# A change to a kernel

A Trainium2 kernel in raw Bass. Each change is traced through the code before it is run; then its result is given, and at the end why.

## The inputs

From the reference program:

~~~python
kernel_name = 'mk_decoder_postln_d2_seqx_r8_660d67'
~~~

The reference program's inputs, by name, type and shape:

~~~text
x: float32 [4, 256, 256]
ctx_512: float32 [4, 256, 64]
L0_attn_Wq: float32 [256, 256]
L0_attn_Wk: float32 [64, 256]
L0_attn_Wv: float32 [64, 256]
L0_attn_memory: float32 [64, 64]
L0_attn_memory_norm: float32 [64, 1]
L0_attn_memory_weight: float32 [1]
L0_xattn_Wq: float32 [64, 64]
L0_xattn_Wk: float32 [64, 64]
L0_xattn_gamma_raw: float32 []
L0_ffn_w_gate: float32 [256, 8]
L0_ffn_wi_0: float32 [8, 256, 128]
L0_ffn_wi_1: float32 [8, 256, 128]
L0_ffn_wo: float32 [8, 128, 256]
L1_attn_rms1_w: float32 [256]
L1_attn_rms2_w: float32 [256]
L1_attn_Wq: float32 [256, 1536]
L1_attn_Wk: float32 [256, 1536]
L1_attn_Wv: float32 [256, 3072]
L1_attn_Wa: float32 [256, 32]
L1_attn_Wb: float32 [256, 32]
L1_attn_Wg: float32 [256, 3072]
L1_attn_dt_bias: float32 [32]
L1_attn_A_log: float32 [32]
L1_attn_conv_q_w: float32 [1536, 4]
L1_attn_conv_k_w: float32 [1536, 4]
L1_attn_conv_v_w: float32 [3072, 4]
L1_attn_gnorm_w: float32 [96]
L1_attn_Wo: float32 [3072, 256]
L1_attn_W1: float32 [256, 704]
L1_attn_W3: float32 [256, 704]
L1_attn_W2: float32 [704, 256]
L1_xattn_Wq: float32 [256, 256]
L1_xattn_Wkv_expand: float32 [512, 64]
L1_xattn_Wout: float32 [256, 256]
L1_ffn_router_w: float32 [8, 256]
L1_ffn_shared_gate: float32 [176, 256]
L1_ffn_shared_up: float32 [176, 256]
L1_ffn_shared_down: float32 [256, 176]
L1_ffn_w_gate: float32 [8, 176, 256]
L1_ffn_w_up: float32 [8, 176, 256]
L1_ffn_w_down: float32 [8, 256, 176]
~~~

## The kernel

This version passes the check below. Parts that the changes do not touch are left out, as marked.

~~~python
import numpy as np
import concourse.bass as bass
from concourse import mybir
from contextlib import ExitStack
F32 = mybir.dt.float32
BF16 = mybir.dt.bfloat16
ALU = mybir.AluOpType
ACT = mybir.ActivationFunctionType
AX = mybir.AxisListType
P = 128
B, S, D = 4, 256, 256
N = B * S
NT = N // P
ST = S // P
DC = D // P
DCTX = 64
LN_EPS = 1e-5
class Steps:
    def __init__(self, eng, sem, passed):
        self.eng, self.sem, self.passed, self.base, self.k = eng, sem, passed, 0, 0
    def done(self, ins):
        ins.then_inc(self.sem, 1)
        self.k += 1
    def wait(self, alone=False, behind=0):
        self.eng.wait_ge(self.sem, self.base + self.k - behind)
        if alone:
            self.eng.sem_inc(self.passed, 1)
    def enter(self, i, per):
        self.before, self.per = self.base + self.k, per
# ... lines 30 to 33 left out
def build(nc, A, out, stages=6, start=0):
    ctx = ExitStack()
    with ctx:
# ... lines 37 to 43 left out
        arena = sb("arena", [P, ARENA])
        arena_at = [0]
        def wk(name, shape, dt=F32):
            n = int(np.prod(shape[1:]))
            words = -(-n // (2 if dt == BF16 else 1))
            words += words % 2
            ap = arena[0:shape[0], arena_at[0]:arena_at[0] + words]
            arena_at[0] += words
            assert arena_at[0] <= ARENA, (name, arena_at[0])
            ap = (ap.bitcast(BF16) if dt == BF16 else ap)[:, 0:n]
            dims = " ".join(f"d{i}" for i in range(1, len(shape)))
            return ap.rearrange(f"p ({dims}) -> p {dims}", **{f"d{i}": shape[i] for i in range(1, len(shape))})
        ps = ctx.enter_context(nc.psum_tensor("ps", [P, 8, 512], F32))
        bank = [ps[:, i, :] for i in range(8)]
# ... lines 58 to 60 left out
        res = sb("res", [P, NT, D])
# ... lines 62 to 79 left out
        def layer_norm_dve(dve, layer):
# ... lines 81 to 89 left out
            dve.tensor_scalar(rstd[:, :], mv[:, :, 1], LN_EPS, None, ALU.add).then_inc(var_ready, 1)
# ... lines 91 to 109 left out
        def store_xT_act(act, turn, reorder):
            n = 0
            for half in range(2):
                for c in range(DC):
# ... lines 114 to 119 left out
                    act.activation(dst, src, ACT.Copy).then_inc(xT_ready, 1)
# ... lines 121 to 405 left out
        def attn0_act(act):
# ... lines 407 to 409 left out
            def store_q(t):
                act.wait_ge(a0_proj, PROJ[f"q{t}"])
                act.activation(a0_qtok[:, t, :], bank[6][:, 0:QW], ACT.Copy).then_inc(a0_act_stored, 1)
# ... lines 413 to 438 left out
            def queries(x):
# ... lines 440 to 442 left out
                act.activation(a0_qm[:, x % 2, :], bank[SB + q_slot[x] % TB][:, 0:S], ACT.Copy).then_inc(a0_probs, 1)
            def ctx_sigmoids():
                act.wait_ge(x1_loaded, 32)
                act.activation(x1_g[:, 1:2], x1_g[:, 0:1], ACT.Sigmoid).then_inc(x1_gamma, 1)
                act.wait_ge(x1_sim_ready, B)
                act.activation(x1_sig[:, :, :, :].rearrange("p b a n -> p (b a n)"),
                               x1_sim[:, :, :, :].rearrange("p b a n -> p (b a n)"), ACT.Sigmoid).then_inc(x1_sig_ready, 1)
            def adjacency_T(b):
                act.wait_ge(a0_scores_T, a_slot[b] + 1)
                act.wait_ge(x1_gamma, 2)
                act.activation(x1_sim[:, b, :, :].rearrange("p a n -> p (a n)"), bank[SB + a_slot[b] % TB][:, :],
                               ACT.Copy, scale=x1_g[:, 2:3]).then_inc(a0_probs, 1)
            for h in range(STEPS0):
                if h == 2:
                    ctx_sigmoids()
                for x in outputs_at(h):
# ... lines 459 to 461 left out
                    act.activation(a0_oT[:, :], bank[7][:, 0:S], ACT.Copy).then_inc(a0_oT_ready, 1)
# ... lines 463 to 469 left out
        def attn0_pool(pool):
# ... lines 471 to 479 left out
            def add_adjacency(b):
                both, flat = x1_sim[:, b, :, :], "p a n -> p (a n)"
                pool.wait_ge(a0_probs, a_slot[b] + 1)
                pool.tensor_tensor(x1_sig[:, b, :, :].rearrange(flat), x1_sig[:, b, :, :].rearrange(flat),
                                   x1_g[:, 2:3].to_broadcast([P, ST * S]), ALU.mult).then_inc(x1_scaled, 1)
                pool.wait_ge(x1_scaled, b + 1)
                pool.tensor_tensor(both.rearrange(flat), both.rearrange(flat), x1_sig[:, b, :, :].rearrange(flat),
                                   ALU.add).then_inc(x1_summed, 1)
# ... lines 488 to 499 left out
        def attn0_dve(dve):
# ... lines 501 to 508 left out
            def store_qk(b, at):
# ... lines 510 to 512 left out
                dve.tensor_copy(x1_qk[:, b % 2, :], bank[at][0:DCTX, :]).then_inc(x1_qk_ready, 1)
# ... lines 514 to 528 left out
            def drop_top(n):
                top, src = top_of(n)
                if n % ROUNDS == ROUNDS - 1:
                    dve.sem_inc(x1_steps, 1)
# ... lines 533 to 590 left out
            def elu():
# ... lines 592 to 594 left out
                dve.tensor_tensor(a0_elu[:, :, :], a0_elu[:, :, :], a0_neg[:, :, :], ALU.add).then_inc(a0_elu_ready, 1)
# ... lines 596 to 618 left out
            for h in range(STEPS0):
# ... lines 620 to 643 left out
                if h == 3:
                    dve.wait_ge(x1_gamma, 1)
                    dve.tensor_scalar(x1_g[:, 2:3], x1_g[:, 1:2], 0.5, None, ALU.mult)
                    dve.tensor_scalar(x1_g[:, 3:4], x1_g[:, 1:2], -1.0, 2.0, ALU.mult, ALU.add).then_inc(x1_gamma, 1)
# ... lines 648 to 660 left out
        E, DFF = 8, 128
# ... lines 662 to 669 left out
        def choose_two_dve(dve):
# ... lines 671 to 681 left out
            dve.sem_inc(rt_shifted, 1)
# ... lines 683 to 729 left out
        def moe0_stream(sp):
            with sp.Fori(0, E // 2) as e2:
                for i in range(2):
# ... lines 733 to 738 left out
                    sp.dma_start(m2_wo[i][:, :].unsqueeze(1),
                                 A["m2_wo"].rearrange("e p n -> p e n")[:, bass.ds(e, 1), :]).then_inc(m2_w[i], 16)
        def moe0_pe(pe):
            pe.sem_inc(m2_down, 8)
# ... lines 743 to 749 left out
            with pe.Fori(0, E // 2) as e2:
                for i in range(2):
                    e = e2 * 2 + i
                    def up(half):
                        pe.wait_ge(m2_hidden, e * 2 + half + 1)
                        for j in range(2):
                            for c in range(DC):
                                ins = pe.matmul(bank[2 * half + j][:, :], m2_wi[j][i][:, c, :],
                                                x_T[:, c, half * 512:(half + 1) * 512],
                                                start=(c == 0), stop=(c == DC - 1))
                        ins.then_inc(m2_up, 1)
                    def down(half):
                        pe.wait_ge(m2_hidden, e * 2 + half + 3)
                        for pair in range(2):
                            pe.wait_ge(m2_added, e * 4 + half * 2 + pair + 1)
                            for j in range(2):
                                ins = pe.matmul(bank[4 + 2 * half + pair][:, j * D:(j + 1) * D],
                                                m2_hid[half][:, (2 * pair + j) * P:(2 * pair + j + 1) * P],
                                                m2_wo[i][:, :], start=True, stop=True)
                            ins.then_inc(m2_down, 1)
# ... lines 770 to 781 left out
        def moe0_dve(dve):
            st = chains["dve"]
            dve.sem_inc(m2_hidden, 2)
            dve.sem_inc(m2_added, 4)
# ... lines 786 to 807 left out
            dve.wait_ge(m2_added, E * 4 + 4)
# ... lines 809 to 915 left out
        def at(name, i):
            n, per = nth[name]
            return i * per + n
        def after(eng, name, i):
            if 0 <= i < NI:
                eng.wait_ge(G[name], at(name, i))
# ... lines 922 to 940 left out
        def rms_act(act, time, src):
# ... lines 942 to 953 left out
            for half in range(2):
                for c in range(DC):
# ... lines 956 to 961 left out
                    act.activation(dst, src_, ACT.Copy, scale=g3_rms[:, time, c:c + 1]).then_inc(rms_T, 1)
        def rms_dve(dve, time, src):
            st = chains["dve"]
            dve.wait_ge(rms_sum, NT * (time + 1))
            dve.tensor_scalar(g3_ms[:, :], g3_ms[:, :], 1.0 / D, 1e-5, ALU.mult, ALU.add).then_inc(rms_ms, 1)
# ... lines 967 to 1029 left out
        def gdn_pe(pe):
# ... lines 1031 to 1300 left out
            for n in range(2 * FC):
                ic, half = n // 2, n % 2
# ... lines 1303 to 1311 left out
            for t in range(NT):
                for ic in range(FC):
                    w_ = min(P, FF - ic * P)
                    ins = pe.matmul(bank[4 + t // 2][:, (t % 2) * D:(t % 2 + 1) * D],
                                    f3_hid[0:w_, ic, t * P:(t + 1) * P], f3_w2[0:w_, ic, :],
                                    start=(ic == 0), stop=(ic == FC - 1))
# ... lines 1318 to 1322 left out
        def gdn_act(act):
# ... lines 1324 to 1338 left out
            for s in range(NI + 2):
# ... lines 1340 to 1342 left out
                def spread(name, x, y, m, w):
                    after(act, "p" + name[1:], i)
                    p = bank_of("p" + name[1:], i)[:, :].rearrange("p (b t) -> p b t", b=NB)
                    act.activation(x[:, m, :, PAD:], p, ACT.Copy)
                    act.activation(y[:, m, :, :], p, ACT.Copy, scale=g3_cw[:, hg, w + m, CS - 1:CS]).then_inc(G[name], 1)
# ... lines 1348 to 1352 left out
                def decays(x):
# ... lines 1354 to 1356 left out
                    act.activation(DX[:, 8 * x:8 * x + 8, :].rearrange("p u n -> p (u n)"), bank_of(f"L{x}", i)[:, :],
                                   ACT.Exp).then_inc(G[f"D{x}"], 1)
# ... lines 1359 to 1373 left out
                def lower_right():
                    after(act, "Y", j)
                    for b in range(NB):
                        o = slice(CK * b + BLK, CK * b + CK)
                        ins = act.activation(Y2[o, :, :].rearrange("p u n -> p (u n)"), bank[0][o, :], ACT.Copy)
                    ins.then_inc(G["Y2"], 1)
                def lower_left():
                    after(act, "Z", j)
                    after(act, "TTd", j)
                    for b in range(NB):
                        e = slice(CK * b, CK * b + BLK)
                        ins = act.activation(TTf[e, :, BLK:CK], bank[1][e, :].rearrange("p (u n) -> p u n", u=U), ACT.Copy,
                                             scale=-1.0)
                    ins.then_inc(G["TTf"], 1)
                def first_state():
                    after(act, "s0", j)
                    act.activation(St[:, :, :, :].rearrange("p b m v -> p b (m v)"), ps[:, 0:2, 0:2 * DV], ACT.Copy)\
                        .then_inc(G["S0"], 1)
                def evict(src, name, dst):
                    after(act, src, j)
                    p = bank[2] if src[0] == "d" else bank[3]
                    act.activation(dst.rearrange("p h v -> p (h v)"), p[:, 0:GV], ACT.Copy).then_inc(G[name], 1)
                def gate(c):
                    after(act, f"g{c}", j)
                    act.activation(gt[:, c * HG:(c + 1) * HG, :].rearrange("p h v -> p (h v)"),
                                   bank_of(f"g{c}", j)[:, 0:GV], ACT.Silu).then_inc(G[f"gs{c}"], 1)
                def evict_oT(c):
                    after(act, f"oT{c}", k)
                    act.activation(oT[:, c, :, :].rearrange("p m n -> p (m n)"), bank_of(f"oT{c}", k)[:, 0:GV], ACT.Copy)\
# ... lines 1403 to 1406 left out
                def keys(x):
# ... lines 1408 to 1411 left out
                    act.activation(kd[i % 2][:, 8 * x:8 * x + 8, :].rearrange("p u d -> p (u d)"),
                                   bank_of(f"tkk{x}", i)[:, :], ACT.Copy).then_inc(G[f"kd{x}"], 1)
# ... lines 1414 to 1448 left out
                if back:
                    lower_left()
                    after(act, "og1", j - 1)
                    gate(0)
                    after(act, "o2", j - 1)
                    evict("d0", "dl0", dl[:, 0, :, :])
# ... lines 1455 to 1460 left out
                if back:
                    gate(1)
# ... lines 1463 to 1468 left out
                if back:
                    after(act, "o3", j - 1)
                    evict("d1", "dl1", dl[:, 1, :, :])
# ... lines 1472 to 1474 left out
                if back:
                    gate(3)
                if outp:
                    evict_oT(1)
                if back:
                    after(act, "sx", j - 1)
                    after(act, "og1", j - 1)
                    evict("o0", "X0", X[:, 0:HG, :])
                if front:
                    queries(0)
                if back:
                    after(act, "o0", j)
                    evict("d2", "dl2", dl[:, 0, :, :])
                if outp:
                    evict_oT(2)
                if back:
                    gate(2)
                    after(act, "o1", j)
                    evict("d3", "dl3", dl[:, 1, :, :])
# ... lines 1494 to 1496 left out
            rms_act(act, 1, res)
# ... lines 1498 to 1503 left out
        def gdn_pool(pool):
# ... lines 1505 to 1507 left out
            pool.tensor_copy(x_tok[:, :, :], res[:, :, :]).then_inc(x_moved, 1)
# ... lines 1509 to 1512 left out
            pool.sem_inc(g3_cleared, 1)
            def decays(i):
                hg, bp = i // 2, i % 2
                after(pool, "L0", i - 1)
                pool.tensor_tensor(gM[:, :, :].rearrange("p (c h) n -> p c h n", h=HG),
                                   tabs[:, 0, NC * bp:NC * bp + NC, HG * hg:HG * hg + HG].unsqueeze(3)
                                   .to_broadcast([P, NC, HG, CK]),
                                   uptoc[:, :].unsqueeze(1).unsqueeze(1).to_broadcast([P, NC, HG, CK]), ALU.mult)\
# ... lines 1521 to 1523 left out
            for s in range(NI + 2):
                i, j, k = s, s - 1, s - 2
                front, back, outp = i < NI, 0 <= j < NI, 0 <= k < NI
                def decay_state(c):
                    hg, bp = j // 2, j % 2
                    after(pool, "S0" if c == 1 else "Sa1", j)
                    pool.tensor_tensor(Sd[:, :, :, :], St[:, :, :, :],
                                       egB[:, :, NC * bp + c, 2 * hg:2 * hg + 2].unsqueeze(3)
                                       .to_broadcast([P, NB, 2, DV]), ALU.mult).then_inc(G[f"Sd{c}"], 1)
# ... lines 1533 to 1540 left out
                def mask_decays():
                    after(pool, "D0", i)
                    pool.tensor_tensor(DX[:, :, :], DX[:, :, :], uptoc[:, :].unsqueeze(1).to_broadcast([P, U, CK]),
                                       ALU.mult).then_inc(G["Dm"], 1)
                def diagonal_blocks():
                    after(pool, "t3", j)
                    after(pool, "d3", j - 1)
                    pool.tensor_tensor(TTf[:, :, :].rearrange("p u (e n) -> p u e n", e=2),
                                       W_c[:, :, :].unsqueeze(2).to_broadcast([P, U, 2, BLK]),
                                       halves[:, :, :].unsqueeze(1).to_broadcast([P, U, 2, BLK]), ALU.mult)\
                        .then_inc(G["TTd"], 1)
                def scale_decays():
                    after(pool, "cc", i)
                    after(pool, "Dm", i)
                    pool.tensor_tensor(DX[:, :, :], DX[:, :, :], cc[:, :].unsqueeze(2).to_broadcast([P, U, CK]),
                                       ALU.mult).then_inc(G["DX"], 1)
                def scale_keys():
                    after(pool, "cc", i)
                    after(pool, "kd1", i)
                    pool.tensor_tensor(kd[i % 2][:, :, :], kd[i % 2][:, :, :],
                                       cd[:, :].unsqueeze(2).to_broadcast([P, U, KP]), ALU.mult).then_inc(G["kdc"], 1)
                def weigh_gates():
                    after(pool, "gs2", j)
                    pool.tensor_tensor(gt[:, :, :], gt[:, :, :], g3_gn[:, :].unsqueeze(1).to_broadcast([P, U, DV]),
                                       ALU.mult).then_inc(G["gtw"], 1)
                def pairs():
# ... lines 1567 to 1569 left out
                    for q in range(4):
                        r = slice(BLK * q, BLK * q + BLK)
                        st_.done(pool.tensor_tensor(W_c[r, :, :], Am[r, :, q % 2 * BLK:(q % 2 + 1) * BLK],
                                                    minus_pairs[r, :].unsqueeze(1).to_broadcast([BLK, U, BLK]), ALU.mult))
                    st_.wait()
                    pool.tensor_tensor(W_c[:, :, :], W_c[:, :, :], ident_blk[:, :].unsqueeze(1).to_broadcast([P, U, BLK]),
                                       ALU.add).then_inc(G["T1"], 1)
# ... lines 1577 to 1601 left out
        def gdn_dve(dve):
# ... lines 1603 to 1609 left out
            st_.done(dve.tensor_tensor(g3_t1[:, :, :], ab[:, :, 0:H],
                                       g3_bias[:, 0, :].unsqueeze(1).to_broadcast([P, NT, H]), ALU.add))
# ... lines 1612 to 1614 left out
            st_.done(dve.tensor_scalar(tabs[:, 1, :, :], tabs[:, 1, :, :], 1.0, None, ALU.add))
            dve.wait_ge(t3_exp, 3)
            dve.tensor_scalar(g3_t2[:, :, :], g3_t2[:, :, :], 1.0, None, ALU.add).then_inc(t3_one, 1)
# ... lines 1618 to 1621 left out
            st_.done(dve.scalar_tensor_tensor(g3_t1[:, :, :], g3_t1[:, :, :], 0.0, g3_t2[:, :, :], ALU.max, ALU.add))
            st_.wait()
            dve.tensor_tensor(tabs[:, 0, :, :], g3_t1[:, :, :], g3_bias[:, 1, :].unsqueeze(1).to_broadcast([P, NT, H]),
# ... lines 1625 to 1628 left out
            for s in range(NI + 2):
                i, j, k = s, s - 1, s - 2
                front, back, outp = i < NI, 0 <= j < NI, 0 <= k < NI
                def conv(name, x, y, w, m, tap):
                    after(dve, f"c{name}{m}{tap - 1}" if tap else f"x{name}{m}", i)
                    dve.scalar_tensor_tensor(y[:, m, :, :], x[:, m, :, tap:tap + S], g3_cw[:, i // 2, w + m, tap:tap + 1],
                                             y[:, m, :, :], ALU.mult, ALU.add).then_inc(G[f"c{name}{m}{tap}"], 1)
# ... lines 1636 to 1641 left out
                def out_means():
                    after(dve, "sx", k)
                    after(dve, "og", k - 1)
                    st_.done(dve.tensor_reduce(ms[:, :], sx[:, :, :], AX.X, ALU.add))
                    st_.wait()
                    dve.scalar_tensor_tensor(ms[:, :], ms[:, :], 1.0 / DV, ssq[k % 2][:, :], ALU.mult, ALU.add)\
                        .then_inc(G["ms"], 1)
                def normalise():
                    after(dve, "og1", k)
                    after(dve, "rs", k)
                    dve.tensor_tensor(og[:, :, :], og[:, :, :], ms[:, :].unsqueeze(2).to_broadcast([P, U, DV]), ALU.mult)\
                        .then_inc(G["og"], 1)
                def key_factors():
# ... lines 1655 to 1658 left out
                    st_.done(dve.tensor_reduce(ssk[:, :], sqk[:, :, :], AX.X, ALU.add))
                    st_.wait()
                    st_.done(dve.tensor_scalar(ssk[:, :], ssk[:, :], 1e-6, None, ALU.add))
# ... lines 1662 to 1671 left out
                def query_factors():
                    after(dve, "sqq0", i)
                    after(dve, "ms", i - 2)
                    st_.done(dve.tensor_reduce(ssq[i % 2][:, :], sqq[:, :, :], AX.X, ALU.add))
                    st_.wait()
                    dve.tensor_scalar(ssq[i % 2][:, :], ssq[i % 2][:, :], 1e-6, 1e-5 * DK, ALU.add, ALU.mult)\
# ... lines 1678 to 1682 left out
                def mask(n):
                    after(dve, f"y{n}", j)
                    dve.tensor_tensor(Yc[:, :, :], bank[0][:, 0:U * 16].rearrange("p (u n) -> p u n", u=U),
                                      y_mask[:, n, :].unsqueeze(1).to_broadcast([P, U, 16]), ALU.mult)\
# ... lines 1687 to 1697 left out
                def values(c):
# ... lines 1699 to 1702 left out
                    dve.tensor_tensor(R[:, c * HG:(c + 1) * HG, :],
                                      bank_of(f"tv{c}", j)[:, 0:GV].rearrange("p (h v) -> p h v", h=HG),
                                      irk[:, c * HG:(c + 1) * HG].unsqueeze(2).to_broadcast([P, HG, DV]), ALU.mult)\
# ... lines 1706 to 1710 left out
                def growth(c):
                    hg, bp = j // 2, j % 2
                    return tabs[:, 2, NC * bp + c, HG * hg:HG * hg + HG].rearrange("p (m hh) -> p hh m", hh=2)\
                        .unsqueeze(3).to_broadcast([P, 2, 2, DV])
# ... lines 1715 to 1725 left out
                def add_state(c):
# ... lines 1727 to 1729 left out
                    dve.tensor_tensor(St[:, :, :, :].rearrange("p b m v -> p b (m v)"),
                                      Sd[:, :, :, :].rearrange("p b m v -> p b (m v)"), ps[:, 0:2, 0:2 * DV], ALU.add)\
                        .then_inc(G[f"Sa{c}"], 1)
                def add_output(c):
# ... lines 1734 to 1736 left out
                    dve.tensor_tensor(Xc, Xc, bank[3][:, 0:GV].rearrange("p (h v) -> p h v", h=HG), ALU.add)\
# ... lines 1738 to 1757 left out
                def add_result(x):
                    after(dve, f"ou{x}", k)
                    t = NC * (k % 2) + 2 * x
                    if k >= 2:
                        after(dve, f"res{x}", k - 2)
                    dst = res[:, t:t + 2, :].rearrange("p t n -> p (t n)")
                    dve.tensor_tensor(dst, dst, bank_of(f"ou{x}", k)[:, :], ALU.add).then_inc(G[f"res{x}"], 1)
# ... lines 1765 to 1854 left out
            rms_dve(dve, 1, res)
            dve.wait_ge(rms_tok, 2 * NT)
            for half in range(2):
                st_.done(dve.tensor_tensor(x_tok[:, 4 * half:4 * half + 4, :], x_tok[:, 4 * half:4 * half + 4, :],
                                           res[:, 4 * half:4 * half + 4, :], ALU.add))
            for n in range(2 * FC):
                ic, half = n // 2, n % 2
                w_ = min(P, FF - ic * P)
                dve.wait_ge(f3_silu, n + 1)
                dve.tensor_tensor(f3_hid[0:w_, ic, half * 512:(half + 1) * 512], f3_act[n % 2][0:w_, :],
                                  bank[2 * (n % 2) + 1][0:w_, :], ALU.mult).then_inc(f3_hidden, 1)
            st_.wait()
            for n in range(4):
                dve.wait_ge(f3_down, n + 1)
                ins = dve.tensor_tensor(res[:, 2 * n:2 * n + 2, :].rearrange("p t n -> p (t n)"), bank[4 + n][:, :],
                                        x_tok[:, 2 * n:2 * n + 2, :].rearrange("p t n -> p (t n)"), ALU.add)
            st_.done(ins)
            st_.wait()
        def constants3_pool(pool):
# ... lines 1874 to 1903 left out
            pool.sem_inc(g3_masks, 1)
        arena_at[0] = 0
        XH, XD = 16, D // 16
# ... lines 1907 to 1912 left out
        x4_wq = sb("x4_wq", [P, DC, D])
        x4_wk = sb("x4_wk", [DCTX, XG * P])
        x4_wv = sb("x4_wv", [DCTX, D])
        x4_wo = sb("x4_wo", [P, DC, D])
# ... lines 1917 to 1971 left out
        def xattn1_pe(pe):
# ... lines 1973 to 1977 left out
            for n in range(4):
                pe.wait_ge(x4_dve_stored if n % 2 else x4_act_stored, n // 2 + 1)
                for t in (2 * n, 2 * n + 1):
                    for c in range(DC):
                        ins = pe.matmul(bank[n][:, (t % 2) * D:(t % 2 + 1) * D], x_T[:, c, t * P:(t + 1) * P],
                                        x4_wq[:, c, :], start=(c == 0), stop=(c == DC - 1))
                ins.then_inc(x4_proj, 1)
            for n in range(4):
                pe.wait_ge(x4_dve_stored if n % 2 else x4_act_stored, n // 2 + 3)
                for t in (2 * n, 2 * n + 1):
                    ins = pe.matmul(bank[4 + n][:, (t % 2) * D:(t % 2 + 1) * D], ctx_T[:, t * P:(t + 1) * P],
# ... lines 1989 to 2076 left out
            for t in range(NT):
                pe.wait_ge(x4_of_ready, 2 * (t // 4) + 2)
                for c in range(DC):
                    ins = pe.matmul(bank[4 + t // 2][:, (t % 2) * D:(t % 2 + 1) * D], x4_of[:, c, t * P:(t + 1) * P],
# ... lines 2081 to 2085 left out
        def xattn1_act(act):
# ... lines 2087 to 2092 left out
            for n in range(0, 4, 2):
                act.wait_ge(x4_proj, 8 + n + 1)
                act.activation(x4_qtok[:, 2 * n:2 * n + 2, :].rearrange("p t (h d) -> p t h d", d=XR)[:, :, :, 0:XD],
                               bank[n][:, :].rearrange("p (t h d) -> p t h d", t=2, d=XD), ACT.Copy)\
                    .then_inc(x4_act_stored, 1)
            for n in range(0, 4, 2):
                act.wait_ge(x4_proj, 12 + n + 1)
                act.activation(x4_vx[:, 2 * n:2 * n + 2, :, 0:XD],
                               bank[4 + n][:, :].rearrange("p (t h d) -> p t h d", t=2, h=XH), ACT.Copy)\
                    .then_inc(x4_act_stored, 1)
            for n in range(0, 8, 2):
                act.wait_ge(x4_proj, 16 + n + 1)
                act.activation(x4_qA[:, n % 4, n // 4 * 512:(n // 4 + 1) * 512], bank[n][:, :], ACT.Copy)\
                    .then_inc(x4_act_stored, 1)
            for h in range(STEPS4):
                for x in chunk4(h - XLAG - 2):
# ... lines 2109 to 2111 left out
                    act.activation(x4_oT[:, :], bank[7][:, 0:S], ACT.Copy).then_inc(x4_oT_ready, 1)
                for x in chunk4(h - 1):
# ... lines 2114 to 2116 left out
                    act.activation(x4_qm[:, x % 3, :], bank[XB + q4_slot[x] % XTB][:, 0:S], ACT.Copy)\
# ... lines 2118 to 2125 left out
            for n in range(4):
                act.wait_ge(x4_of_blocks, n + 1)
                act.activation(x4_of[:, n % 2, (n // 2) * 512:(n // 2 + 1) * 512]
                               .rearrange("p (k b t) -> p b k t", k=4, b=2),
                               bank[n][:, :].rearrange("p (b k t) -> p b k t", k=4, b=2), ACT.Copy)\
# ... lines 2131 to 2138 left out
        def xattn1_dve(dve):
            st = chains["dve"]
            dve.wait_ge(x4_causal, 1)
            for n in range(1, 8, 2):
                dve.wait_ge(x4_proj, n + 1)
                dve.tensor_scalar(x4_km[:, n // 2, n % 2 * 512:(n % 2 + 1) * 512], bank[n][:, :], x4_kone[:, 1:2],
                                  x4_kone[:, 0:1], ALU.mult, ALU.add).then_inc(x4_dve_stored, 1)
# ... lines 2146 to 2167 left out
            def norm(x):
# ... lines 2169 to 2175 left out
                dve.tensor_tensor(x4_o[:, b * ST:(b + 1) * ST, XG * c:XG * c + XG, :], o[:, :, :, 0:XD],
                                  x4_ri[:, x % 2, :, :].unsqueeze(3).to_broadcast([P, ST, XG, XD]), ALU.mult)\
# ... lines 2178 to 2180 left out
                    row_max(u)
                for x in chunk4(h - XLAG - 2):
                    norm(x)
            for n in range(4):
                dve.wait_ge(x4_result, n + 1)
                ins = dve.tensor_tensor(res[:, 2 * n:2 * n + 2, :].rearrange("p t n -> p (t n)"), bank[4 + n][:, :],
                                        x_tok[:, 2 * n:2 * n + 2, :].rearrange("p t n -> p (t n)"), ALU.add)
            st.done(ins)
            st.wait()
        arena_at[0] = 0
        IW = 176
        IC = 2
        IP = IW // IC
        m5_router = sb("m5_router", [P, DC, E])
        m5_sh = sb("m5_sh", [P, 2, DC, IW])
        m5_shd = sb("m5_shd", [IP, IC, D])
        m5_words = 2 * 2 * DC * IW + 2 * IC * D + E * DC * IW + E * IC * D // 2
        arena_at[0] = ARENA - 2 * DC * FF - m5_words
        m5_stage = [wk(f"m5_stage{i}", [P, 2, DC, IW]) for i in range(2)]
        m5_staged = [wk(f"m5_staged{i}", [IP, IC, D]) for i in range(2)]
        m5_gu = wk("m5_gu", [P, E, 2 * DC * IW], BF16)
        m5_dn = wk("m5_dn", [IP, E, IC * D], BF16)
# ... lines 2203 to 2209 stand in the diff
        m5_geb = [wk(f"m5_geb{i}", [IP, 512], BF16) for i in range(2)]
        m5_ueb = [wk(f"m5_ueb{i}", [IP, 512], BF16) for i in range(2)]
        m5_sgb = [wk(f"m5_sgb{i}", [IP, 512], BF16) for i in range(2)]
# ... lines 2213 to 2218 stand in the diff
        m5_xT_ready = sem("m5_xT_ready")
        m5_logits = sem("m5_logits")
        m5_logits_read = sem("m5_logits_read")
        m5_s_up = sem("m5_s_up")
        m5_s_sig = sem("m5_s_sig")
        m5_s_hid = sem("m5_s_hid")
        m5_s_down = sem("m5_s_down")
        m5_s_added = sem("m5_s_added")
        m5_up = sem("m5_up")
        m5_ge = sem("m5_ge")
        m5_sg = sem("m5_sg")
        m5_ue = sem("m5_ue")
        m5_he = sem("m5_he")
        m5_down = sem("m5_down")
        m5_de = sem("m5_de")
        m5_mul = sem("m5_mul")
        m5_acc = sem("m5_acc")
        def moe1_sync(sp):
            for dst, src in ((m5_router[:, :, :], A["m5_routerT"].rearrange("(c p) n -> p c n", p=P)),
                             (m5_sh[:, 0, :, :], A["m5_sgT"].rearrange("(c p) n -> p c n", p=P)),
                             (m5_sh[:, 1, :, :], A["m5_suT"].rearrange("(c p) n -> p c n", p=P)),
                             (m5_shd[:, :, :], A["m5_sdT"].rearrange("(c p) n -> p c n", p=IP))):
                sp.dma_start(dst, src).then_inc(m5_loaded, 16)
        def moe1_stream(sp):
            with sp.Fori(0, E // 2) as e2:
                for i in range(2):
                    e = e2 * 2 + i
                    sp.wait_ge(m5_cast, e + 1)
                    for j, name in enumerate(("m5_wgT", "m5_wuT")):
                        sp.dma_start(m5_stage[i][:, j, :, :].unsqueeze(1),
                                     A[name].rearrange("e (c p) n -> p e c n", p=P)[:, bass.ds(e, 1), :, :])\
                            .then_inc(m5_arrived[i], 16)
                    sp.dma_start(m5_staged[i][:, :, :].unsqueeze(1),
                                 A["m5_wdT"].rearrange("e (c p) n -> p e c n", p=IP)[:, bass.ds(e, 1), :, :])\
                        .then_inc(m5_arrived[i], 16)
        def moe1_cast_pool(pool):
            pool.sem_inc(m5_cast, 2)
            with pool.Fori(0, E // 2) as e2:
                for i in range(2):
                    e = e2 * 2 + i
                    pool.wait_ge(m5_arrived[i], (e2 + 1) * 48)
                    pool.sem_inc(pool_passed, 1)
                    pool.tensor_copy(m5_gu[:, bass.ds(e, 1), :].rearrange("p a n -> p (a n)"),
                                     m5_stage[i][:, :, :, :].rearrange("p j c n -> p (j c n)"))
                    pool.tensor_copy(m5_dn[:, bass.ds(e, 1), :].rearrange("p a n -> p (a n)"),
                                     m5_staged[i][:, :, :].rearrange("p c n -> p (c n)")).then_inc(m5_cast, 1)
        def moe1_pe(pe):
            pe.wait_ge(m5_loaded, 64)
            for t in range(NT):
                for c in range(DC):
                    ins = pe.matmul(bank[4][:, t * E:(t + 1) * E], x_T[:, c, t * P:(t + 1) * P], m5_router[:, c, :],
                                    start=(c == 0), stop=(c == DC - 1))
            ins.then_inc(m5_logits, 1)
            for u in range(4):
                half, ic = u // 2, u % 2
                if u >= 2:
                    pe.wait_ge(m5_s_hid, u - 1)
                for j in range(2):
                    for c in range(DC):
                        ins = pe.matmul(bank[2 * (u % 2) + j][0:IP, :], m5_sh[:, j, c, ic * IP:(ic + 1) * IP],
                                        x_T[:, c, half * 512:(half + 1) * 512], start=(c == 0), stop=(c == DC - 1))
                ins.then_inc(m5_s_up, 1)
            pe.wait_ge(m5_logits_read, 1)
            for q in range(4):
                half = q // 2
                pe.wait_ge(m5_s_hid, 2 * half + 2)
                for j in range(2):
                    t = 2 * (q % 2) + j
                    for ic in range(IC):
# ... lines 2288 to 2320 stand in the diff
            for u in range(4):
                if u >= 2:
# ... lines 2323 to 2341 stand in the diff
            dve.tensor_copy(rt_logits[:, :, :].rearrange("p t e -> p (t e)"), bank[4][:, 0:NT * E])\
                .then_inc(m5_logits_read, 1)
            dve.wait_ge(m5_logits_read, 1)
# ... lines 2345 to 2352 stand in the diff
                dve.tensor_tensor(m5_hid[half][:, ic, :], m5_sig[u % 2][:, :], bank[2 * (u % 2) + 1][0:IP, :],
                                  ALU.mult).then_inc(m5_s_hid, 1)
            for q in range(4):
                dve.wait_ge(m5_s_down, q + 1)
                dve.scalar_tensor_tensor(res[:, 2 * q:2 * q + 2, :].rearrange("p t n -> p (t n)"),
# ... lines 2358 to 2392 stand in the diff
            st.wait()
            pool.affine_select(ident[:, :], ident[:, :], pattern=[[-1, P]], compare_op=ALU.not_equal, fill=1.0,
                               base=0, channel_multiplier=1).then_inc(consts_ready, 1)
            st.done(pool.memset(a0_kscale[:, :], SCALE0))
            st.done(pool.memset(a0_kone[:, :], 0.0))
            st.wait()
            for g in range(NQ):
                r = slice(GR * g, GR * g + GR)
                st.done(pool.affine_select(a0_kscale[r, :], a0_kscale[r, :], pattern=[[-DH, HC]], compare_op=ALU.is_ge,
                                           fill=0.0, base=0, channel_multiplier=1))
                st.done(pool.affine_select(a0_kone[r, :], a0_kone[r, :], pattern=[[-1, HC]], compare_op=ALU.not_equal,
                                           fill=1.0, base=-HC * DH, channel_multiplier=1))
            st.wait()
            for g in range(NQ):
                r = slice(GR * g, GR * g + GR)
                st.done(pool.affine_select(a0_kscale[r, :], a0_kscale[r, :], pattern=[[DH, HC]], compare_op=ALU.is_ge,
                                           fill=0.0, base=DH - 1, channel_multiplier=-1))
            st.wait()
            pool.sem_inc(a0_masks, 1)
        def constants4_pool(pool):
            st = chains["pool"]
            st.done(pool.memset(causal_f[:, :, :], 0.0))
            st.done(pool.memset(x4_kone[:, 0:1], 0.0))
# ... lines 2416 to 2431 left out
            for at in (0, S):
                st.done(pool.tensor_copy(causal_bf[:, at:at + P], causal_f[:, 0, :]))
                st.done(pool.tensor_copy(causalT_bf[:, at:at + P], causal_f[:, 1, :]))
            st.wait()
            pool.sem_inc(x4_causal, 1)
# ... lines 2437 to 2483 left out
        def _(dve):
            chains["dve"] = Steps(dve, dve_steps, dve_passed)
            dve.wait_ge(x_loaded, 32)
            dve.sem_inc(ln_done, NT)
# ... lines 2488 to 2499 left out
def layouts(inputs):
    a = {k: np.asarray(v) for k, v in inputs.items()}
    c = np.ascontiguousarray
    kqv, cw = np.zeros((8, D, 7, P), np.float32), np.zeros((8, 7, P, 4), np.float32)
    for at, name in ((0, "k"), (2, "q")):
        w_, cw_ = a["L1_attn_W" + name].reshape(D, 8, 2, 2, 48), a[f"L1_attn_conv_{name}_w"].reshape(8, 2, 2, 48, 4)
        for hh in range(2):
            kqv[:, :, at:at + 2, 64 * hh:64 * hh + 48] = w_[:, :, :, hh, :].transpose(1, 0, 2, 3)
            cw[:, at:at + 2, 64 * hh:64 * hh + 48, :] = cw_[:, :, hh, :, :]
    kqv[:, :, 4:7, :] = a["L1_attn_Wv"].reshape(D, 8, 3, P).transpose(1, 0, 2, 3)
    cw[:, 4:7, :, :] = a["L1_attn_conv_v_w"].reshape(8, 3, P, 4)
    x4_wkP = np.zeros((DCTX, 16, 32), np.float32)
    x4_wkP[:, :, 0:16] = a["L1_xattn_Wkv_expand"].T[:, 0:D].reshape(DCTX, 16, 16)
    wq, wkv = a["L0_attn_Wq"].T.reshape(D, 4, 8, 8), a["L0_attn_Wk"].T.reshape(D, 8, 8)
    memory = np.concatenate([a["L0_attn_memory"], a["L0_attn_memory_norm"]], axis=1).reshape(8, 8, 65)
    wq_pad, wk_pad = (np.zeros((D, 3, 4, 4, 8), np.float32) for _ in range(2))
# ... lines 2516 to 2521 left out
    return {
# ... lines 2523 to 2528 left out
        "x4_wqT": c(a["L1_xattn_Wq"].T), "x4_wkP": x4_wkP, "x4_wvT": c(a["L1_xattn_Wkv_expand"].T[:, D:]), "x4_woT": c(a["L1_xattn_Wout"].T),
# ... lines 2530 to 2535 left out
        "g3_wo": c(a["L1_attn_Wo"].reshape(8, 3, P, D).transpose(0, 2, 1, 3)), "g3_cw": c(cw.transpose(2, 0, 1, 3)),
# ... lines 2537 to 2543 left out
def kernel(**inputs):
# ... lines 2545 to 2550 left out
    out = nc.dram_tensor("out", (B, S, D), F32, kind="ExternalOutput").ap()
# ... lines 2552 to 2554 left out
~~~

## The check

Each version is built for the chip and then run in the instruction-level simulator with its race detector on. The run must end, and the outputs must be finite and agree with the reference within bounds. A version can fail by a data race, a semaphore race, a deadlock, NaN or inf, wrong values, a read of memory that it has not written, or a refusal by the build. The simulator fills memory that was never written with NaN and refuses most reads of bytes that still belong to an earlier tile.

## Change 1, to the kernel above

~~~diff
--- before.py
+++ after.py
@@ -2203,7 +2203,6 @@
         m5_end, arena_at[0] = arena_at[0], 0
         assert m5_end <= ARENA - 2 * DC * FF
         m5_xT = wk("m5_xT", [P, DC, N], BF16)
-        m5_comb = wk("m5_comb", [P, NT, E])
         m5_comb_bf = wk("m5_comb_bf", [P, NT, E], BF16)
         m5_sig = [wk(f"m5_sig{i}", [IP, 512]) for i in range(2)]
         m5_hid = [wk(f"m5_hid{i}", [IP, IC, 512]) for i in range(2)]
@@ -2213,6 +2212,7 @@
         m5_heb = [wk(f"m5_heb{i}", [IP, IC, 512], BF16) for i in range(2)]
         m5_deb = [wk(f"m5_deb{i}", [P, 2, D], BF16) for i in range(4)]
         m5_prod = [wk(f"m5_prod{i}", [P, 2, D], BF16) for i in range(4)]
+        M5_LAG = 3
         m5_loaded = sem("m5_loaded")
         m5_arrived = [sem(f"m5_arrived{i}") for i in range(2)]
         m5_cast = sem("m5_cast")
@@ -2288,33 +2288,39 @@
                         ins = pe.matmul(bank[4 + q][:, j * D:(j + 1) * D], m5_hid[half][:, ic, t * P:(t + 1) * P],
                                         m5_shd[:, ic, :], start=(ic == 0), stop=(ic == IC - 1))
                 ins.then_inc(m5_s_down, 1)
-            pe.wait_ge(m5_s_added, 4)
             pe.wait_ge(m5_cast, E + 2)
             pe.wait_ge(m5_xT_ready, 1)
-            pe.sem_inc(m5_down, 4)
-            with pe.Fori(0, E) as e:
-                for u in range(4):
-                    half, ic = u // 2, u % 2
-                    pe.wait_ge(m5_he, e * 4 + u + 1)
-                    for j in range(2):
-                        for c in range(DC):
-                            ins = pe.matmul(bank[2 * (u % 2) + j][0:IP, :],
-                                            m5_gu[:, bass.ds(e, 1), (j * DC + c) * IW + ic * IP:
-                                                  (j * DC + c) * IW + (ic + 1) * IP].rearrange("p a n -> p (a n)"),
-                                            m5_xT[:, c, half * 512:(half + 1) * 512],
-                                            start=(c == 0), stop=(c == DC - 1))
-                    ins.then_inc(m5_up, 1)
-                for q in range(4):
-                    half = q // 2
-                    pe.wait_ge(m5_he, e * 4 + 2 * half + 4)
-                    pe.wait_ge(m5_de, e * 4 + q + 1)
-                    for j in range(2):
-                        t = 2 * (q % 2) + j
-                        for ic in range(IC):
-                            ins = pe.matmul(bank[4 + q][:, j * D:(j + 1) * D], m5_heb[half][:, ic, t * P:(t + 1) * P],
-                                            m5_dn[:, bass.ds(e, 1), ic * D:(ic + 1) * D]
-                                            .rearrange("p a n -> p (a n)"), start=(ic == 0), stop=(ic == IC - 1))
-                    ins.then_inc(m5_down, 1)
+            def up(n):
+                e, half, ic = n // 4, n % 4 // 2, n % 2
+                if n >= 2:
+                    pe.wait_ge(m5_ge, n - 1)
+                    pe.wait_ge(m5_ue, n - 1)
+                else:
+                    pe.wait_ge(m5_s_hid, n + 3)
+                for j in range(2):
+                    for c in range(DC):
+                        at = (j * DC + c) * IW + ic * IP
+                        ins = pe.matmul(bank[2 * (n % 2) + j][0:IP, :], m5_gu[:, e, at:at + IP],
+                                        m5_xT[:, c, half * 512:(half + 1) * 512], start=(c == 0), stop=(c == DC - 1))
+                ins.then_inc(m5_up, 1)
+            def down(n):
+                e, q, half = n // 4, n % 4, n % 4 // 2
+                pe.wait_ge(m5_he, e * 4 + 2 * half + 2)
+                if n >= 4:
+                    pe.wait_ge(m5_de, n - 3)
+                else:
+                    pe.wait_ge(m5_s_added, n + 1)
+                for j in range(2):
+                    t = 2 * (q % 2) + j
+                    for ic in range(IC):
+                        ins = pe.matmul(bank[4 + q][:, j * D:(j + 1) * D], m5_heb[half][:, ic, t * P:(t + 1) * P],
+                                        m5_dn[:, e, ic * D:(ic + 1) * D], start=(ic == 0), stop=(ic == IC - 1))
+                ins.then_inc(m5_down, 1)
+            for s in range(4 * E + M5_LAG):
+                if s < 4 * E:
+                    up(s)
+                if s >= M5_LAG:
+                    down(s - M5_LAG)
         def moe1_act(act):
             act.activation(m5_xT[:, :, :], x_T[:, :, :], ACT.Copy).then_inc(m5_xT_ready, 1)
             exp_logits_act(act, rt_time["moe1"])
@@ -2323,19 +2329,24 @@
                     act.wait_ge(m5_s_hid, u - 1)
                 act.wait_ge(m5_s_up, u + 1)
                 act.activation(m5_sig[u % 2][:, :], bank[2 * (u % 2)][0:IP, :], ACT.Sigmoid).then_inc(m5_s_sig, 1)
-            act.sem_inc(m5_de, 4)
-            with act.Fori(0, E) as e:
-                for u in range(4):
-                    act.wait_ge(m5_up, e * 4 + u + 1)
-                    act.activation(m5_geb[u % 2][:, :], bank[2 * (u % 2)][0:IP, :], ACT.Copy).then_inc(m5_ge, 1)
-                    act.wait_ge(m5_he, e * 4 + u + 1)
-                    act.wait_ge(m5_ge, e * 4 + u + 1)
-                    act.activation(m5_sgb[u % 2][:, :], m5_geb[u % 2][:, :], ACT.Sigmoid).then_inc(m5_sg, 1)
-                for q in range(4):
-                    act.wait_ge(m5_mul, e * 4 + q + 1)
-                    act.wait_ge(m5_down, e * 4 + q + 5)
-                    act.activation(m5_deb[q][:, :, :].rearrange("p a n -> p (a n)"), bank[4 + q][:, :], ACT.Copy)\
-                        .then_inc(m5_de, 1)
+            def gate(n):
+                act.wait_ge(m5_up, n + 1)
+                act.activation(m5_geb[n % 2][:, :], bank[2 * (n % 2)][0:IP, :], ACT.Copy).then_inc(m5_ge, 1)
+                if n >= 2:
+                    act.wait_ge(m5_he, n - 1)
+                act.wait_ge(m5_ge, n + 1)
+                act.activation(m5_sgb[n % 2][:, :], m5_geb[n % 2][:, :], ACT.Sigmoid).then_inc(m5_sg, 1)
+            def evict(n):
+                act.wait_ge(m5_down, n + 1)
+                if n >= 4:
+                    act.wait_ge(m5_mul, n - 3)
+                act.activation(m5_deb[n % 4][:, :, :].rearrange("p a n -> p (a n)"), bank[4 + n % 4][:, :], ACT.Copy)\
+                    .then_inc(m5_de, 1)
+            for s in range(4 * E + M5_LAG):
+                if s < 4 * E:
+                    gate(s)
+                if s >= M5_LAG:
+                    evict(s - M5_LAG)
         def moe1_dve(dve):
             st = chains["dve"]
             dve.wait_ge(m5_logits, 1)
@@ -2345,8 +2356,6 @@
             choose_two_dve(dve)
             weights_dve(dve, rt_time["moe1"], chosen_only=False)
             st.done(dve.tensor_copy(m5_comb_bf[:, :, :], rt_w[:, :, :]))
-            st.wait()
-            st.done(dve.tensor_copy(m5_comb[:, :, :], m5_comb_bf[:, :, :]))
             for u in range(4):
                 half, ic = u // 2, u % 2
                 dve.wait_ge(m5_s_sig, u + 1)
@@ -2358,35 +2367,42 @@
                                          x_tok[:, 2 * q:2 * q + 2, :].rearrange("p t n -> p (t n)"), 2.0,
                                          bank[4 + q][:, :], ALU.mult, ALU.add).then_inc(m5_s_added, 1)
             st.wait()
-            dve.sem_inc(m5_he, 2)
-            dve.sem_inc(m5_mul, 4)
-            with dve.Fori(0, E) as e:
-                for u in range(4):
-                    half, ic = u // 2, u % 2
-                    dve.wait_ge(m5_up, e * 4 + u + 1)
-                    dve.tensor_copy(m5_ueb[u % 2][:, :], bank[2 * (u % 2) + 1][0:IP, :]).then_inc(m5_ue, 1)
-                    dve.wait_ge(m5_down, e * 4 + half * 2 + 2)
-                    dve.wait_ge(m5_sg, e * 4 + u + 1)
-                    dve.wait_ge(m5_ue, e * 4 + u + 1)
-                    dve.tensor_tensor(m5_heb[half][:, ic, :], m5_sgb[u % 2][:, :], m5_ueb[u % 2][:, :], ALU.mult)\
-                        .then_inc(m5_he, 1)
-                for q in range(4):
-                    dve.wait_ge(m5_acc, e * 4 + q + 1)
-                    dve.wait_ge(m5_de, e * 4 + q + 5)
-                    for j in range(2):
-                        ins = dve.tensor_scalar(m5_prod[q][:, j, :], m5_deb[q][:, j, :],
-                                                m5_comb[:, 2 * q + j, bass.ds(e, 1)], None, ALU.mult)
-                    ins.then_inc(m5_mul, 1)
-            dve.wait_ge(m5_acc, E * 4 + 4)
+            def store_up(n):
+                dve.wait_ge(m5_up, n + 1)
+                dve.tensor_copy(m5_ueb[n % 2][:, :], bank[2 * (n % 2) + 1][0:IP, :]).then_inc(m5_ue, 1)
+            def hidden(n):
+                e, half, ic = n // 4, n % 4 // 2, n % 2
+                if e:
+                    dve.wait_ge(m5_down, (e - 1) * 4 + 2 * half + 2)
+                dve.wait_ge(m5_sg, n + 1)
+                dve.wait_ge(m5_ue, n + 1)
+                dve.tensor_tensor(m5_heb[half][:, ic, :], m5_sgb[n % 2][:, :], m5_ueb[n % 2][:, :], ALU.mult)\
+                    .then_inc(m5_he, 1)
+            def weigh(n):
+                e, q = n // 4, n % 4
+                dve.wait_ge(m5_de, n + 1)
+                if n >= 4:
+                    dve.wait_ge(m5_acc, n - 3)
+                dve.tensor_tensor(m5_prod[q][:, :, :], m5_deb[q][:, :, :],
+                                  m5_comb_bf[:, 2 * q:2 * q + 2, e:e + 1].to_broadcast([P, 2, D]), ALU.mult)\
+                    .then_inc(m5_mul, 1)
+            for s in range(4 * E + M5_LAG + 1):
+                if s < 4 * E:
+                    store_up(s)
+                if 1 <= s <= 4 * E:
+                    hidden(s - 1)
+                if s >= M5_LAG + 1:
+                    weigh(s - M5_LAG - 1)
+            dve.wait_ge(m5_acc, 4 * E)
         def moe1_pool(pool):
             pool.wait_ge(m5_s_added, 4)
-            pool.sem_inc(m5_acc, 4)
-            with pool.Fori(0, E) as e:
-                for q in range(4):
-                    pool.wait_ge(m5_acc, e * 4 + q + 1)
-                    pool.wait_ge(m5_mul, e * 4 + q + 5)
-                    pool.tensor_tensor(res[:, 2 * q:2 * q + 2, :], res[:, 2 * q:2 * q + 2, :], m5_prod[q][:, :, :],
-                                       ALU.add).then_inc(m5_acc, 1)
+            for n in range(4 * E):
+                q = n % 4
+                if n >= 4:
+                    pool.wait_ge(m5_acc, n - 3)
+                pool.wait_ge(m5_mul, n + 1)
+                pool.tensor_tensor(res[:, 2 * q:2 * q + 2, :], res[:, 2 * q:2 * q + 2, :], m5_prod[q][:, :, :],
+                                   ALU.add).then_inc(m5_acc, 1)
         def constants_pool(pool):
             st = chains["pool"]
             st.done(pool.memset(ident[:, :], 0.0))
~~~

### Trace

1. Hunks in order.
 - 2203: drops the SBUF arena buffer `m5_comb` [P, NT, E] F32. Later `wk` buffers move down.
 - 2212: adds `M5_LAG = 3`.
 - PE: the `Fori` over E becomes an unrolled software pipeline of `up(n)` and `down(n)`, n = 0..31. Banks 0-3 take up, 4-7 take down. Semaphores are m5_ge, m5_ue, m5_s_hid, m5_he, m5_de, m5_s_added, m5_up, m5_down.
 - ACT: `gate(n)` and `evict(n)` at lag 3; the pre-increment `sem_inc(m5_de, 4)` goes.
 - DVE first: the copy into `m5_comb` goes, with the `st.wait()` before it.
 - DVE second: `store_up`, `hidden`, `weigh`; the pre-increments of m5_he and m5_mul go; `weigh` is one tensor_tensor with a broadcast bf16 operand.
 - Pool: unrolled accumulation; the pre-increment of m5_acc goes.

2. Space. `m5_comb` took 8*8 = 64 words and nothing is added, so the low part of the arena in use shrinks. The freed place is reused by shifted neighbours. All later offsets drop by 64 words, an even number, so alignment stays. Buffers after it (m5_comb_bf, m5_sig, m5_hid, ...) all start from offset 0 after m5_xT. They must not overlap m5_stage, m5_gu and m5_dn, which sit higher in the arena; the shift only moves their end down.

3. Other users of `m5_comb`. The printed uses are the removed copy and the removed `tensor_scalar`. The new `weigh` reads `m5_comb_bf`, written by `st.done(dve.tensor_copy(m5_comb_bf[:, :, :], rt_w[:, :, :]))`. Is that write ordered before the first read? `st.wait()` after the q loop stands in the context: `Steps.wait` waits for base + k, which includes that done. It precedes `store_up(0)`. Closed.

4. PE up, PSUM reuse. up(0) writes banks 0,1 and up(1) banks 2,3. Shared-expert unit u used banks 2*(u%2)+j; the last users are u=2 (banks 0,1) and u=3 (banks 2,3). up(0) waits `m5_s_hid >= 3`, up(1) `>= 4`. m5_s_hid u is the DVE multiply reading bank 2*(u%2)+1, which waits m5_s_sig u+1, the ACT read of bank 2*(u%2). So both readers of u=2 are finished at count 3, provided counts are in order; DVE increments follow one queue's completions. Closed. For n>=2, m5_ge >= n-1 means gate(n-2) copied bank 2*(n%2), and m5_ue >= n-1 means store_up(n-2) copied the odd bank. Both readers are covered.

5. PE down. down(n) writes bank 4+q. n<4 waits `m5_s_added >= n+1`: the DVE q=n read of bank 4+n. Bank 4 also held logits, read before m5_logits_read, which PE awaited earlier. n>=4 waits `m5_de >= n-3`, evict(n-4) done. Closed. m5_heb[half]: needs hidden for e*4+2*half and +1, that is m5_he >= e*4+2*half+2. e=0, half=0: 2; half=1: 4. Matches the counter without pre-increment. m5_hid reuse is unaffected.

6. Start of up: weights. `pe.wait_ge(m5_cast, E + 2)` is 10: 2 pre-increments plus 8 casts. Each cast increment sits on the m5_dn copy, after the m5_gu copy on Pool. This pair is unchanged; completion order between the Pool's two copies is per core in FIFO. m5_xT_ready is waited on. m5_gu[:, e, at:at+IP]: (j*2+c)*176+ic*88 up to 704, the row 2*DC*IW = 704. Shape [P, 88], bf16 against bf16 m5_xT. Good. m5_dn[:, e, ic*256:...] has IP=88 partitions matching m5_heb slice [88, 128]. Good.

7. ACT gate. gate(n) writes geb[n%2]. The earlier reader is the sigmoid of gate(n-2), on ACT itself. Is that ordered? gate(n-1) waited `m5_he >= n-2`, i.e. hidden(n-3), which waited m5_sg >= n-2, i.e. sigmoid(n-3) done. Sigmoid(n-2) is m5_sg n-1. For gate(n)'s first copy the wait is m5_up >= n+1. up(n) waits m5_ge >= n-1 (copy n-2) and m5_ue >= n-1. Neither implies sigmoid n-2 finished. In the old code, the copy of u waited m5_up e*4+u+1, and up waited m5_he >= e*4+u+1, i.e. real hidden count n-1, so hidden(n-2), so sigmoid(n-2). The new code loosened that: the write of geb[n%2] follows sigmoid(n-2)'s read with no semaphore. Between them in the ACT queue lie copy(n-1), sigmoid(n-1) and maybe evict.

8. Does something else on ACT cover it? Between sigmoid(n-2) and copy(n), sigmoid(n-1) waited `m5_ge >= n`, i.e. copy(n-1) completed. copy(n-1) follows sigmoid(n-2) in ACT's strict FIFO. Skill pages state ScalarE queues are strict FIFO, so copy(n-1)'s completion implies sigmoid(n-2) completed, for in-order execution. At n=2: copy0, sig0 (ge>=1), copy1, sig1 (waits ge>=2, copy1 done), copy2. copy1 started after sig0, and in order completion puts sig0's read before copy2's write. The hazard is thus covered if the detector credits in-order completion. The kernel relies on this elsewhere: counting semaphores on one engine, where m5_ge >= k identifies the k-th copy.

9. sgb[n%2]: sigmoid(n) waits `m5_he >= n-1`, hidden(n-2) done reading sgb. Good. ueb[n%2]: store_up(n) writes ueb after hidden(n-2) read it on the same DVE. DVE order: store_up(n-1), hidden(n-2), store_up(n). hidden(n-2) is immediately before store_up(n), with weigh(n-5) between from s=4 on. Is there a wait? At s=2: store_up(2) waits m5_up >= 3; up(2) waits m5_ge >= 1 and m5_ue >= 1. Nothing waits on m5_he 1 here. So store_up(2) writes ueb[0] directly behind hidden(0), which reads ueb[0], with no semaphore. In the old code m5_up 3 implied m5_he.

10. Is that write-after-read a race? On one engine's queue, the Trainium skill's VectorE page says the DRAIN holds the next op until the pipe empties and warns specifically that read-after-write is unsafe; it does not flag write-after-read. Passing code for comparison: in attn0_dve, `dve.tensor_scalar(x1_g[:, 2:3], ...)` followed by another read does not show a WAR. In gdn, `mask(n)` writes Yc each time but waits on y{n}, which covers it. In `spread`, two ACT reads only. In old moe1_act, geb copy(n) was covered. In gdn's `for n in range(2 * FC)` loops, `f3_act` is covered through PE/ACT. So the printed code does not settle whether the detector forgives it. In-order streaming means the reader fetches element k before a later instruction writes it, so physically it is safe.

11. DVE heb: hidden(n), e>=1, waits `m5_down >= (e-1)*4+2*half+2`: down of both q of that half of e-1. Good. weigh(n): m5_de >= n+1; prod[q] reuse waits m5_acc >= n-3, Pool's read n-4 done. Operands: deb [P,2,256] bf16, comb_bf[:, 2q:2q+2, e:e+1] to [P,2,256], bf16, step 0; in1 is a legal broadcast tensor, like others in bf16/F32. Product of bf16 pairs rounds to bf16 as before. deb[n%4]: evict waits m5_mul >= n-3. Good.

12. Deadlock by order. s=3 on PE: up(3) needs ge 2, ue 2; down(0) needs he 2 and s_added 1. DVE: store_up(2), hidden(1) at s=2; store_up(3) needs up(3). he 2 comes from s=2, no need of down. ACT s=3: gate(3) needs he 2, then evict(0). DVE s=4: store_up(4), hidden(3), weigh(0). Mid, hidden(4) at s=5 waits down 2; down(1) is PE s=4 after up(4), needing ge 3, ue 3, he 2. Fine. hidden(6) at s=7 waits down 4: down(3) at PE s=6, needs he 4 (DVE s=4), and up(6) needs ue 5. Fine. down(4) at PE s=7 needs he 6 (hidden(5), DVE s=6, needing down 2). up(7) needs ue 6. evict(4) needs mul 1. Fine. Last: s=34 down(31) he 32 from DVE s=32; weigh(31) at s=35. No cycle.

13. Pool: res[q] n waits acc n-3, then mul n+1; m5_s_added 4 first. DVE ends with `m5_acc >= 32`. Counts agree with 8*4.

14. Weighing. Values, counts and operands agree. The riskiest access is store_up(2) overwriting ueb[0] right behind hidden(0) with only DVE program order; the in-order queue closes it as write-after-read. The geb pair is closed by `act.wait_ge(m5_ge, n + 1)`. The forecast is a pass, with a data race on ueb as the remaining risk.

Verdict before the run: it passes the check (chance of passing: 77 in 100).

### Result

The version failed with a data race.

~~~text
RaceCondition: Single-core race (core 0)
WRITE(arena) without proper synchronization with prior op READ(arena) which is DVE instruction #2021, but this WRITE is only synchronized with DVE instructions through #2019.
Prior Instruction I-8129 : DVE TensorTensor wait:S[m5_ue]>=1 out=[dt.bfloat16@arena_set+11328:[[70400, 88], [1, 512]]] in=[dt.bfloat16@arena_set+10304:[[70400, 88], [1, 512]], dt.bfloat16@arena_set+9280:[[70400, 88], [1, 512]]] op=AluOpType.mult  update:S[m5_he]++1
Current Instruction I-8131 : DVE TensorCopy wait:S[m5_up]>=3 out=[dt.bfloat16@arena_set+9280:[[70400, 88], [1, 512]]] in=[dt.float32@ps_set+512:[[4096, 88], [1, 512]]]  update:S[m5_ue]++1
~~~

## Trying a fix

Step 9 found this: READ #2021 (I-8129) is `hidden(0)` on `m5_ueb[0]`, WRITE I-8131 is `store_up(2)`. #2019, `store_up(0)`, is covered by `m5_ue>=1`. The repair must wait for `hidden(n-2)`, on DVE, leaving PE's early bank reuse. `m5_geb` is covered by `m5_ge`.

~~~diff
--- before.py
+++ after.py
@@ -2370,4 +2370,6 @@
             def store_up(n):
                 dve.wait_ge(m5_up, n + 1)
+                if n >= 2:
+                    dve.wait_ge(m5_he, n - 1)
                 dve.tensor_copy(m5_ueb[n % 2][:, :], bank[2 * (n % 2) + 1][0:IP, :]).then_inc(m5_ue, 1)
             def hidden(n):
~~~

`store_up(n)` now waits for `m5_he >= n - 1`, the increment of `hidden(n-2)`, the last reader of the same `m5_ueb` half. That instruction always stands earlier in the DVE stream, so no cycle arises, and no count or buffer changes. The other reused buffers each have a completion wait in their chain. The remaining risk is a second fault behind the first, in the shifted arena places or in left-out lines. Chance of passing: 88 in 100.

The patched version passed the check.

The pass confirms that waiting for `hidden(n-2)` removes the reported race, and the check found no second fault behind it; the patched version was not run on a chip. The patch cures the fault by real ordering. It gives up only the overlap between `store_up(n)` and the end of `hidden(n-2)`, and keeps two buffers, the lag of 3 and PE's early bank reuse.

## Why change 1 failed

The rule, taken from the message, is that DVE queue order does not count as synchronization for a write after a read: the writer needs a wait or an explicit drain that covers the reader's completion. Before the change `pe.wait_ge(m5_he, e * 4 + u + 1)`, with `m5_he` pre-incremented by 2, held each `up` until the `hidden` two units earlier was done, so the copy behind `m5_up` was ordered too.

On a chip, the Trainium skill's VectorE page says that the next op starts only after the pipe empties, except that an op that is not held starts earlier. A late overwrite of elements already streamed in seems unlikely, and the harm is unclear.

The trace in hindsight. Step 9 found the exact pair, "with no semaphore", and step 10 then answered only for the chip, which does not decide what the detector reports: "In-order streaming means the reader fetches element k before a later instruction writes it, so physically it is safe." Whether the detector forgives queue order was left open there and then resolved as a pass in step 14.

Step 10 also took the DRAIN as a general hold; the page says that a next op that is not held starts earlier.

Step 8's closure of the geb pair holds, but through a semaphore and not through queue order alone: sigmoid(n-1) waits `m5_ge >= n`, so copy(n-1), which follows sigmoid(n-2), is complete. The patched version passed with that pair unchanged.

To carry over. When a rewrite replaces a cross-engine wait that also covered a same-engine buffer reuse (here PE's wait on `m5_he`), check each reused slot for a semaphore that proves its last reader finished; under this checker, program order on the DVE queue does not prove it.
